# A change to a kernel

A Trainium2 kernel in raw Bass for eight cores. Each change is traced through the code before it is run; then its result is given, and at the end why.

## The inputs

From the reference program:

~~~python
kernel_name = 'mk_xattn_ffn_d2_seqx_r8_f94c9b'
~~~

The reference program's inputs, by name, type and shape, before any split over the cores:

~~~text
x: float32 [128, 64, 128]
ctx_1024: float32 [128, 64, 128]
L0_xattn_Wq: float32 [128, 512]
L0_xattn_Wk: float32 [128, 512]
L0_xattn_Wv: float32 [128, 512]
L0_xattn_Wo: float32 [512, 128]
L0_xattn_bo: float32 [128]
L0_ffn_scale: float32 [128]
L0_ffn_gate_w: float32 [16, 128]
L0_ffn_gate_b: float32 [16]
L0_ffn_mlp1_w: float32 [16, 256, 128]
L0_ffn_mlp1_b: float32 [16, 256]
L0_ffn_mlp2_w: float32 [16, 128, 128]
L0_ffn_mlp2_b: float32 [16, 128]
L1_xattn_Wq: float32 [128, 128]
L1_xattn_Wk: float32 [128, 128]
L1_xattn_Wv: float32 [128, 128]
L1_xattn_Wo: float32 [128, 128]
L1_xattn_bo: float32 [128]
L1_ffn_choice: float32 [8, 128]
L1_ffn_W1: float32 [8, 128, 512]
L1_ffn_W2: float32 [8, 512, 128]
~~~

## The kernel

This version passes the check below. Parts that the changes do not touch are left out, as marked.

~~~python
from contextlib import ExitStack
import concourse.bass as bass
from concourse import mybir
F32 = mybir.dt.float32
F32R = mybir.dt.float32r
U32 = mybir.dt.uint32
I32 = mybir.dt.int32
ALU = mybir.AluOpType
ACT = mybir.ActivationFunctionType
AX = mybir.AxisListType
CORES = 8
TILES = 2
P = 128
D = 128
SEQ = 64
TILE = 512
SUBS = TILE // P
ROWS = TILE // SEQ
H0, DH0 = 8, 64
H1, DH1 = 16, 8
HB = H1 // 2
E0, K0 = 16, 4
E1, K1, F1 = 8, 2, 512
C1 = F1 // P
BIASED = 3
BLOCKS = (TILE * K1 - P) // P + E1
SLOTS = BLOCKS * P
PER_EXPERT = TILE // P
GROUP = 4
GROUPS = -(-BLOCKS // GROUP)
RING = 6
EPS = 1e-5
ALPHA, LIMIT = 1.702, 7.0
LOW = -3.0e38
PACK = {}
# ... lines 36 to 39 left out
PACK_WIDTH = sum(w for _, w in PACK.values())
ROW_WIDTH = 2 * D + E0
def first_keys(t):
    steps = [("ctx_split", 0), ("combine", 0), ("combine", 1)] if t == 0 else []
    steps += [("ln_stats", 1), ("k0", 0), ("k0", 1), ("ln_apply", 1)]
    for j in range(2, H0):
        steps += [("k0", j)]
        if j == 3:
            steps += [("T", 1)]
        if (j, t) == (5, 0):
            steps += [("w10", 0)]
        if j >= 4:
            steps += [("v0", j - 4)]
    return steps
def first_scores(t):
    steps = []
    for j in range(SUBS + 3):
        if j < SUBS:
            steps += [("S0", j), ("exp0", j), ("v0", 4 + j)]
        if 0 <= j - 1 < SUBS:
            steps += [("norm0", j - 1)]
        if 0 <= j - 2 < SUBS:
            steps += [("PT0", j - 2)]
        if 0 <= j - 3 < SUBS:
            steps += [("PV0", j - 3)]
    return steps
def first_routes(t):
    late = [("w20", 0)] if t == 0 else []
    steps = [("res0", 0), ("ln_stats", 2)] + late + [("ln_apply", 2), ("T", 2), ("gate", 0), ("route_a", 0),
                                                     ("route_b", 0), ("route_c", 0)]
    return steps
def first_experts():
    steps = []
    for e in range(E0 + 3):
        if 0 <= e - 3:
            steps += [("acc0", e - 3)]
        if e - 3 == BIASED - 1:
            steps += [("rT", 0)]
        if e < E0:
            steps += [("h0", e)]
        if 0 <= e - 1 < E0:
            steps += [("s0", e - 1)]
        if 0 <= e - 2 < E0:
            steps += [("y0", e - 2)]
        if e - 3 == BIASED - 1:
            steps += [("rb", 0)]
    return steps
def second_keys():
    return [("k1", 0), ("v1", 0), ("v1", 1)]
def second_scores():
    steps = [("ln_stats", 3), ("ln_apply", 3), ("T", 3), ("q1", 0)]
    for j in range(SUBS + 3):
        if j < SUBS:
            steps += [("S1", j), ("exp1", j)]
        if 0 <= j - 1 < SUBS:
            steps += [("norm1", j - 1)]
        if 0 <= j - 2 < SUBS:
            steps += [("PT1", j - 2)]
        if 0 <= j - 3 < SUBS:
            steps += [("PV1", j - 3)]
    return steps
def second_routes():
    return [("oT", 0), ("wo", 0), ("res1", 0), ("ln_stats", 4), ("ln_apply", 4), ("T", 4), ("gate", 1),
            ("route_a", 1), ("route_b", 1), ("rank", 0), ("place", 0), ("scatter", 0), ("route_c", 1), ("share", 0)]
def second_experts():
    steps = [("fetch", b) for b in range(RING)] + [("turn", 0)]
    for b in range(BLOCKS + 2):
        if b < BLOCKS:
            steps += [("h1", b)]
        if 0 <= b - 1 < BLOCKS:
            steps += [("s1", b - 1)]
        if 0 <= b - 2:
            steps += [("y1", b - 2)]
            if b - 2 + RING < BLOCKS:
                steps += [("fetch", b - 2 + RING)]
            if (b - 2) % GROUP == GROUP - 1 or b - 2 == BLOCKS - 1:
                steps += [("put", (b - 2) // GROUP)]
        if b % GROUP == 1 and b // GROUP + 1 < GROUPS:
            steps += [("turn", b // GROUP + 1)]
    return steps + [("get", s) for s in range(SUBS)] + [("acc1", s) for s in range(SUBS)] + [("store", 0)]
def of(t, steps):
    return [(name, j, t) for name, j in steps]
def braid(x, y):
    out, n = [], 0
    for i, step in enumerate(x):
        out.append(step)
        upto = n if step[0] == "gate" else len(y) * (i + 1) // len(x)
        out += y[n:upto]
        n = upto
    return out
ATTENTION = (of(0, first_keys(0)) + of(1, [("ctx_split", 0)]) + of(0, first_scores(0))
# ... lines 131 to 134 left out
EXPERTS = [step for experts in (first_experts(), second_experts()) for t in range(TILES) for step in of(t, experts)]
BEHIND = "00000000000000000000000000000000000000000000000000000022200000000904340051100030014310000031000055300823143040324232020060311027002040000000100010100130001042322360452240143024026600"
def woven():
    steps, left = [], list(EXPERTS)
    for step, digit in zip(ATTENTION, BEHIND):
        n = int(digit, 36)
        steps += [step] + left[:n]
        left = left[n:]
    return steps + left
SCHEDULE = woven()
TURNS = [s for s in first_experts() if s[0] in ("h0", "y0")]
BLOCK_TURNS = [s for s in second_experts() if s[0] in ("turn", "h1")]
def last_of_group(b):
    return min(b - b % GROUP + GROUP, BLOCKS) - 1
def banks_of(name, j, t=0):
    if (name, j) in TURNS:
        return [5 + TURNS.index((name, j)) % 3]
    if name in ("rT", "rb"):
        return banks_of("y0", BIASED - 1)
    if name == "k0":
        return [j % 2]
    if name == "v0":
        return [2 + j % 2]
    if name == "v1":
        return [2 + j]
    if name in ("k1", "q1", "gate", "rank", "oT"):
        return [0]
    if name == "wo":
        return [1]
    if name == "T":
        return [4]
    if name == "S0":
        return [j % 2]
    if name == "PT0":
        return [2 + j % 2]
    if name == "S1":
        return [0, 1]
    if name == "PT1":
        return [2, 3]
    if name in ("PV0", "PV1"):
        return [4] if j == SUBS - 1 else []
    if name in ("turn", "h1"):
        n = BLOCK_TURNS.index((name, j))
        return [(5, 6, 3)[n % 3]] if t else [5 + n % 2]
    if name == "y1":
        return [(7, 2)[j // GROUP % 2] if t else 7] if j == last_of_group(j) else []
    return []
USES = {b: [s for s in SCHEDULE if b in banks_of(*s)] for b in range(8)}
def use(bank, name, j, t):
    return USES[bank].index((name, j, t)) + 1
ROUTE_STEPS = 8
def build_program(nc, x, ctxT, qk0, vo0, pack, rows, b20, w10T, w20T, w11, w21, out):
    with ExitStack() as ctx:
        def sb(name, shape, dt=F32):
            return ctx.enter_context(nc.sbuf_tensor(name, shape, dt))
        def sem(name):
            return ctx.enter_context(nc.semaphore(name))
        def per_tile(name, shape, dt=F32):
            return [sb(f"{name}_{t}", shape, dt) for t in range(TILES)]
        def sems(name):
            return [sem(f"{name}_{t}") for t in range(TILES)]
        A_hi = sb("A_hi", [P, H0, D], F32R)
        A_lo = sb("A_lo", [P, H0, D], F32R)
# ... lines 198 to 205 left out
        def weight(name):
            at, width = PACK[name]
            return packed[:, at:at + width]
# ... lines 209 to 212 left out
        ident = sb("ident", [P, P])
        minus_half = sb("minus_half", [P, 2, SUBS])
        ones = sb("ones", [P, P])
        earlier = sb("earlier", [P, P])
        zeros = sb("zeros", [P, D])
        above = sb("above", [P, PER_EXPERT])
        before = sb("before", [P, E1, E1 * PER_EXPERT])
        block_at = sb("block_at", [P, BLOCKS])
        row_at = sb("row_at", [P, 1])
        band = sb("band", [P, HB])
        bands = sb("bands", [P, H1])
        ctx_t = per_tile("ctx_t", [P, TILE])
        x_in = per_tile("x_in", [P, SUBS, D])
        x1 = per_tile("x1", [P, SUBS, D])
        x3 = per_tile("x3", [P, SUBS, D])
        acc = x_in
        z = per_tile("z", [P, SUBS, D])
        zT = per_tile("zT", [P, TILE])
        st = per_tile("st", [P, SUBS, 6])
        mv = per_tile("mv", [P, SUBS, 2])
        vv = per_tile("vv", [P, 2, SUBS])
        rs = per_tile("rs", [P, 2, SUBS])
# ... lines 235 to 254 left out
        summed = per_tile("summed", [P, E1, E1 * PER_EXPERT])
        base = per_tile("base", [P, E1])
        pos = per_tile("pos", [P, SUBS, E1])
        p8 = per_tile("p8", [P, SUBS, 8])
        slot = per_tile("slot", [P, SUBS * K1], U32)
        passed = per_tile("passed", [P, BLOCKS, E1 - 1])
        owner = per_tile("owner", [P, BLOCKS])
# ... lines 262 to 268 left out
        tz = sb("tz", [P, SUBS, D])
# ... lines 270 to 275 left out
        xT0 = sb("xT0", [P, SLOTS])
# ... lines 277 to 281 left out
        g0, s0, th1, s1 = work[:, 0:3, :], work[:, 3:6, :], work[:, 6:8, :], work[:, 8:12, :]
        raw10 = work[:, 0:4, :]
        kp_flat = kp[:, :, :].rearrange("p h n -> p (h n)")
        half = H0 * D
        a_flat = [a[:, :, :].rearrange("p h d -> p (h d)").bitcast(F32) for a in (A_hi, A_lo)]
        xb = [[a_flat[P * b // half][:, P * b % half:P * b % half + P] for b in range(BLOCKS)],
              [kp_flat[:, P * b:P * b + P] for b in range(BLOCKS)]]
        xb_group = [[a_flat[TILE * g // half][:, TILE * g % half:TILE * g % half + TILE] for g in range(GROUPS)],
                    [kp_flat[:, TILE * g:TILE * g + TILE] for g in range(GROUPS)]]
        xT = [xT0[:, :], kp_flat[:, SLOTS:2 * SLOTS]]
        y_rows = xT
        picked = [v[:, 0:SUBS * K1 * D] for v in xT]
        slots_in = [nc.dram_tensor(f"slots_in_{t}", [SLOTS, D], F32, kind="Internal").ap() for t in range(TILES)]
        w12 = nc.dram_tensor("w12", [P * E1, 2 * F1], F32, kind="Internal").ap()
        slots_out = [nc.dram_tensor(f"slots_out_{t}", [SLOTS, D], F32, kind="Internal").ap() for t in range(TILES)]
        ps01 = ctx.enter_context(nc.psum_tensor("ps01", [P, 2, TILE], F32))
        ps23 = ctx.enter_context(nc.psum_tensor("ps23", [P, 2, TILE], F32))
        ps4 = ctx.enter_context(nc.psum_tensor("ps4", [P, TILE], F32))
        ps56 = ctx.enter_context(nc.psum_tensor("ps56", [P, 2, TILE], F32))
        ps7 = ctx.enter_context(nc.psum_tensor("ps7", [P, TILE], F32))
        BANK = [ps01[:, 0, :], ps01[:, 1, :], ps23[:, 0, :], ps23[:, 1, :], ps4[:, :],
                ps56[:, 0, :], ps56[:, 1, :], ps7[:, :]]
        full = [sem(f"full{b}") for b in range(8)]
        free = [sem(f"free{b}") for b in range(8)]
        loaded = {n: sem(f"loaded_{n}") for n in ("qk0", "vo0", "pack", "rows", "b20", "w10", "w20")}
        x_loaded, ctx_loaded, stored = sems("x_loaded"), sems("ctx_loaded"), sem("stored")
        pool_drained = sem("pool_drained")
        waited_apart = sem("waited_apart")
        consts = sem("consts")
        prep_products = sem("prep_products")
# ... lines 312 to 315 left out
        zeroed = sem("zeroed")
# ... lines 317 to 321 left out
        scattered = sems("scattered")
        block_loaded = [[sem(f"block_loaded_{t}_{g}") for g in range(GROUPS)] for t in range(TILES)]
        fetched = [sem(f"fetched_{i}") for i in range(RING)]
        y1_done = sem("y1_done")
        share_step = sems("share_step")
        put_done = sems("put_done")
        get_done = [[sem(f"get_done_{t}_{s}") for s in range(SUBS)] for t in range(TILES)]
        acc_step = sems("acc_step")
        banding = sem("banding")
        bn_done = sems("bn_done")
        var_ready = sems("var_ready")
        rstd_ready = sems("rstd_ready")
        z_ready = sems("z_ready")
        z2_ready = sems("z2_ready")
# ... lines 336 to 351 left out
        th1_ready = sems("th1_ready")
        def wait_full(eng, b, name, j, t):
            eng.wait_ge(full[b], use(b, name, j, t))
        def wait_emptied(eng, b, name, j, t):
            eng.wait_ge(free[b], use(b, name, j, t))
        def wait_free(eng, b, name, j, t):
            if use(b, name, j, t) > 1:
                eng.wait_ge(free[b], use(b, name, j, t) - 1)
        def wait_y1_done(eng, n):
            t, j = n // BLOCKS, n % BLOCKS
            if j == last_of_group(j):
                wait_full(eng, banks_of("y1", j, t)[0], "y1", j, t)
            else:
                eng.wait_ge(y1_done, (BLOCKS - GROUPS) * t + j - j // GROUP + 1)
        def wait_apart(eng, s, value):
            eng.wait_ge(s, value)
            eng.sem_inc(waited_apart, 1)
        def probabilities(eng, j, t):
            e = ex0[:, j, :].rearrange("p (h m) -> p h m", h=H0)
            eng.wait_ge(inv_done[t], j + 1)
            eng.tensor_tensor(e, e, ri[t][:, j, :].unsqueeze(2).to_broadcast([P, H0, SEQ]),
                              ALU.mult).then_inc(prob_ready[t], 1)
        block = ctx.enter_context(nc.Block())
        @block.sync
        def _(sp):
            sp.dma_start(ex[:, 0, :], qk0).then_inc(loaded["qk0"], 16)
            sp.dma_start(ctx_t[0][:, :], ctxT[0]).then_inc(ctx_loaded[0], 16)
            sp.dma_start(x_in[0][:, :, :], x[0]).then_inc(x_loaded[0], 16)
            sp.dma_start(pt[:, 0, :], vo0).then_inc(loaded["vo0"], 16)
            sp.dma_start(rows_b[:, :], rows.broadcast_to([P, ROW_WIDTH])).then_inc(loaded["rows"], 16)
            sp.dma_start(raw10, w10T).then_inc(loaded["w10"], 16)
            sp.dma_start(ctx_t[1][:, :], ctxT[1]).then_inc(ctx_loaded[1], 16)
            sp.dma_start(x_in[1][:, :, :], x[1]).then_inc(x_loaded[1], 16)
            sp.dma_start(packed[:, :], pack).then_inc(loaded["pack"], 16)
            sp.dma_start(b2r[:, :], b20).then_inc(loaded["b20"], 16)
            sp.dma_start(w20[:, :, :], w20T).then_inc(loaded["w20"], 16)
            sp.dma_start(w12[:, 0:F1], w11.rearrange("p e f -> (p e) f")).then_inc(joined, 16)
            sp.dma_start(w12[:, F1:2 * F1].rearrange("(p e) n -> p e n", e=E1),
                         w21.rearrange("p (e c) d -> p e (c d)", c=C1)).then_inc(joined, 16)
            sp.wait_ge(consts, 1)
            for t in range(TILES):
                sp.dma_start(slots_in[t].rearrange("(b p) d -> p b d", p=P),
                             zeros[:, :].unsqueeze(1).to_broadcast([P, BLOCKS, D])).then_inc(zeroed, 16)
            for name, j, t in SCHEDULE:
                if name == "scatter":
                    sp.wait_ge(scattered[t], 16 * SUBS * K1)
                    for g in range(GROUPS):
                        n = min(GROUP, BLOCKS - GROUP * g)
                        rows_in = slots_in[t][TILE * g:TILE * g + P * n, :].rearrange("(b p) d -> p b d", p=P)
                        sp.dma_start(xb_group[t][g][:, 0:P * n].rearrange("p (b d) -> p b d", d=D),
                                     rows_in).then_inc(block_loaded[t][g], 16)
                elif name == "put":
                    b = min(GROUP * j + GROUP, BLOCKS) - 1
                    wait_emptied(sp, banks_of("y1", b, t)[0], "y1", b, t)
                    rows_out = slots_out[t][TILE * j:P * b + P, :].rearrange("(b p) d -> p b d", p=P)
                    sp.dma_start(rows_out, y_rows[t][:, TILE * j:P * b + P].rearrange("p (b d) -> p b d", d=D)
                                 ).then_inc(put_done[t], 16)
                elif name == "store":
                    sp.wait_ge(acc_step[t], SUBS * K1)
                    sp.dma_start(out[t], acc[t][:, :, :]).then_inc(stored, 16)
            sp.wait_ge(stored, 16 * TILES)
        @block.tensor
        def _(pe):
            def mm3(dst, l_hi, l_lo, r_hi, r_lo):
                pe.matmul(dst, l_hi, r_lo, start=True, stop=False)
                pe.matmul(dst, l_lo, r_hi, start=False, stop=False)
                return pe.matmul(dst, l_hi, r_hi, start=False, stop=True)
            for name, j, t in SCHEDULE:
# ... lines 420 to 431 left out
                elif name == "k0":
# ... lines 433 to 436 left out
                    wait_free(pe, b, name, j, t)
                    mm3(BANK[b], A_hi[:, j, :], A_lo[:, j, :], op_hi[:, :], op_lo[:, :]).then_inc(full[b], 1)
                elif name == "v0":
                    if j == 0:
# ... lines 441 to 445 left out
                    pe.matmul(BANK[b][0:SEQ, :], seq, Cw[:, 0, :, :], start=True, stop=True)
                    pe.matmul(BANK[b][SEQ:P, :], seq, Cw[:, 1, :, :], start=True, stop=True).then_inc(full[b], 1)
                elif name == "k1":
                    if t == 0:
                        pe.wait_ge(loaded["pack"], 16)
                    wait_free(pe, 0, name, j, t)
                    pe.matmul(BANK[0], wk1, ctx_t[t][:, :], start=True, stop=True).then_inc(full[0], 1)
                elif name == "T":
                    if t == 0 and j == 1:
                        pe.wait_ge(consts, 1)
                    pe.wait_ge(z_ready[t], j)
                    wait_free(pe, b, name, j, t)
                    src = tz if j == 2 else z[t]
                    for s in range(SUBS):
                        mm = pe.transpose(BANK[b][:, P * s:P * s + P], src[:, s, :], ident[:, :])
                    mm.then_inc(full[b], 1)
                elif name == "S0":
                    if j == 0:
                        wait_emptied(pe, 4, "T", 1, t)
                        wait_emptied(pe, 1, "k0", H0 - 1, t)
                    wait_free(pe, b, name, j, t)
                    for r in range(2):
# ... lines 468 to 477 left out
                elif name == "PV0":
                    wait_emptied(pe, 2 + j % 2, "PT0", j, t)
                    if j == 0:
                        wait_emptied(pe, banks_of("v0", ROWS - 1)[0], "v0", ROWS - 1, t)
                        wait_free(pe, 4, name, SUBS - 1, t)
                    for i in range(H0 // 2):
# ... lines 484 to 607 left out
                elif name == "turn":
                    pe.wait_ge(block_loaded[t][j], 16)
                    wait_free(pe, b, name, j, t)
                    for i in range(min(GROUP, BLOCKS - GROUP * j)):
                        mm = pe.transpose(BANK[b][:, P * i:P * i + P], xb[t][GROUP * j + i], ident[:, :])
                    mm.then_inc(full[b], 1)
                elif name == "h1":
                    if j % GROUP == 0:
                        wait_emptied(pe, banks_of("turn", j // GROUP, t)[0], "turn", j // GROUP, t)
                    n = BLOCKS * t + j
                    pe.wait_ge(fetched[n % RING], 16 * (n // RING + 1))
# ... lines 619 to 621 left out
                                       xT[t][:, P * j:P * j + P], start=True, stop=True, skip_group_check=True)
                    mm.then_inc(full[b], 1)
                elif name == "y1":
                    hb, last = banks_of("h1", j, t)[0], last_of_group(j)
                    yb = banks_of(name, last, t)[0]
                    wait_emptied(pe, hb, "h1", j, t)
                    if j % GROUP == 0:
                        wait_free(pe, yb, name, last, t)
                    n = BLOCKS * t + j
                    for c in range(C1):
                        mm = pe.matmul(BANK[yb][:, P * (j % GROUP):P * (j % GROUP) + P],
                                       s1[:, j % 4, P * c:P * c + P], w12_at[:, n % RING, F1 + D * c:F1 + D * c + D],
                                       start=(c == 0), stop=(c == C1 - 1), skip_group_check=True)
                    mm.then_inc(full[yb] if j == last else y1_done, 1)
        @block.scalar
        def _(act):
            def copy_out(b, dst, name, j, t, **how):
                wait_full(act, b, name, j, t)
                act.activation(dst, BANK[b], ACT.Copy, **how).then_inc(free[b], 1)
            for name, j, t in SCHEDULE:
                banks = banks_of(name, j, t)
# ... lines 643 to 702 left out
                elif name == "h0":
                    wait_emptied(act, b, name, j, t)
                    if j >= 3:
                        wait_full(act, banks_of("y0", j - 3)[0], "y0", j - 3, t)
                    act.activation(s0[:, j % 3, :], g0[:, j % 3, :], ACT.Tanh,
                                   scale=ALPHA / 2).then_inc(tanh_done[t], 1)
# ... lines 709 to 716 left out
                elif name == "h1":
                    if j >= 2:
                        wait_emptied(act, banks_of(name, j - 2, t)[0], name, j - 2, t)
                    wait_full(act, b, name, j, t)
                    act.activation(th1[:, j % 2, :], BANK[b], ACT.Tanh, scale=0.5).then_inc(th1_ready[t], 1)
# ... lines 722 to 725 left out
        def _(dve):
            def row_max(b, name, j, t):
                wait_full(dve, b, name, j, t)
                m = mx[t][:, j % 2, HB * b:HB * b + HB] if name == "S1" else mx0[t][:, j, :]
                dve.tensor_reduce(m, BANK[b].rearrange("p (h m) -> p h m", h=8), AX.X, ALU.max,
                                  negate=True).then_inc(max_done[t], 1)
            def layer_norm(dst, src, kind, t):
                for s in range(SUBS):
                    ins = dve.tensor_scalar(dst[:, s, :], src[:, s, :], mv[t][:, s, 0:1], rs[t][:, kind, s:s + 1],
                                            ALU.subtract, ALU.mult)
                return ins
            def part_wv1():
                dve.wait_ge(loaded["pack"], 16)
                for r in range(2):
                    pairs = wv1[:, r, :].rearrange("p (i r d) -> p i r d", r=2, d=DH1)
                    ins = dve.memset(pairs[:, :, 1 - r, :], 0.0)
                ins.then_inc(prep_v, 1)
            def mark_bands():
                dve.wait_ge(consts, 1)
                dve.tensor_reduce(bands[:, :], ident[:, :].rearrange("p (h d) -> p h d", d=DH1), AX.X,
                                  ALU.add).then_inc(banding, 1)
                dve.wait_ge(banding, 1)
                dve.tensor_tensor(band[:, :], bands[:, 0:HB], bands[:, HB:H1], ALU.add).then_inc(banding, 1)
            for name, j, t in SCHEDULE:
                banks = banks_of(name, j, t)
# ... lines 751 to 757 left out
                elif name == "v0":
                    wait_full(dve, b, name, j, t)
                    dve.tensor_copy(vp[:, j, :], BANK[b]).then_inc(free[b], 1)
                elif name == "ln_stats":
                    src = x_in[t] if j == 1 else x1[t] if j < 4 else x3[t]
# ... lines 763 to 766 left out
                    elif j == 3:
                        wait_emptied(dve, banks_of("y0", E0 - 1)[0], "y0", E0 - 1, t)
                    else:
                        wait_emptied(dve, 1, "wo", 0, t)
                    for s in range(SUBS):
                        ins = dve.bn_stats(st[t][:, s, :], src[:, s, :])
                    ins.then_inc(bn_done[t], 1)
                    wait_apart(dve, bn_done[t], 2 * j - 1)
                    for s in range(SUBS):
                        ins = dve.bn_aggr(mv[t][:, s, :], st[t][:, s, :])
                    ins.then_inc(bn_done[t], 1)
                    dve.wait_ge(bn_done[t], 2 * j)
                    var = mv[t][:, :, 1]
                    ins = dve.tensor_scalar(vv[t][:, 0, :], var, EPS, None, ALU.add)
                    if j == 2:
                        ins = dve.tensor_scalar(vv[t][:, 1, :], var, 1.0 + EPS, EPS * EPS, ALU.mult, ALU.add)
                    ins.then_inc(var_ready[t], 1)
                elif name == "ln_apply":
                    src = x_in[t] if j == 1 else x1[t] if j < 4 else x3[t]
                    if j == 2:
                        dve.wait_ge(rstd_ready[t], j)
                        layer_norm(tz, src, 1, t).then_inc(z_ready[t], 1)
                    dve.wait_ge(rstd_ready[t], j)
                    if j == 3:
                        dve.wait_ge(x1z_ready[t], 1)
                    layer_norm(z[t], src, 0, t).then_inc(z2_ready[t] if j == 2 else z_ready[t], 1)
                elif name == "ctx_split":
                    dve.wait_ge(ctx_hi_done[t], 1)
                    dve.tensor_tensor(op_lo[:, :], ctx_t[t][:, :], op_hi[:, :].bitcast(F32),
# ... lines 796 to 802 left out
                elif name == "exp1":
# ... lines 804 to 806 left out
                    dve.tensor_tensor(ex1[j % 3][:, TILE:2 * TILE].rearrange("p (h m) -> p h m", h=HB),
                                      BANK[1].rearrange("p (h m) -> p h m", h=HB),
                                      mx[t][:, j % 2, HB:H1].unsqueeze(2).to_broadcast([P, HB, SEQ]),
                                      ALU.add).then_inc(free[1], 1)
                elif name == "norm0":
                    wait_emptied(dve, j % 2, "S0", j, t)
# ... lines 813 to 815 left out
                elif name == "norm1":
                    dve.wait_ge(exp_done[t], j + 1)
                    dve.tensor_reduce(sm[t][:, j % 2, :], ex1[j % 3].rearrange("p (h m) -> p h m", h=H1),
                                      AX.X, ALU.add).then_inc(sum_done[t], 1)
                    dve.wait_ge(sum_done[t], j + 1)
                    dve.reciprocal(ri1[t][:, j, :], sm[t][:, j % 2, :]).then_inc(inv_done[t], 1)
# ... lines 822 to 926 left out
                elif name == "place":
# ... lines 928 to 957 left out
                    dve.wait_ge(place_step[t], 6)
                    dve.tensor_reduce(owner[t][:, :], passed[t][:, :, :], AX.X, ALU.add).then_inc(place_step[t], 1)
                    dve.wait_ge(place_step[t], 7)
                    dve.tensor_scalar(rows_at[t][:, :], owner[t][:, :], row_at[:, 0:1], None,
                                      ALU.add).then_inc(owner_ready[t], 1)
                elif name == "share":
                    wide = [P, K1, SUBS, E1]
# ... lines 965 to 969 left out
                    dve.scalar_tensor_tensor(out=mine[t][:, :, :, :], in0=mine[t][:, :, :, :], scalar=0.5,
                                             in1=r1[t][:, :, :].unsqueeze(1).to_broadcast(wide), op0=ALU.mult,
                                             op1=ALU.mult).then_inc(share_step[t], 1)
                    dve.wait_ge(share_step[t], 2)
                    dve.tensor_reduce(share[t][:, :, :], mine[t][:, :, :, :], AX.X,
                                      ALU.add).then_inc(share_step[t], 1)
                elif name == "turn":
                    wait_full(dve, b, name, j, t)
                    n = P * min(GROUP, BLOCKS - GROUP * j)
                    dve.tensor_copy(xT[t][:, TILE * j:TILE * j + n], BANK[b][:, 0:n]).then_inc(free[b], 1)
                elif name == "put":
                    last = min(GROUP * j + GROUP, BLOCKS) - 1
                    yb = banks_of("y1", last, t)[0]
                    wait_full(dve, yb, "y1", last, t)
                    n = P * (last + 1 - GROUP * j)
                    dve.tensor_copy(y_rows[t][:, TILE * j:TILE * j + n], BANK[yb][:, 0:n]).then_inc(free[yb], 1)
                elif name == "acc1":
                    dve.wait_ge(get_done[t][j], 16 * K1)
                    if j == 0:
                        dve.wait_ge(share_step[t], 3)
                    for k in range(K1):
                        if k:
                            dve.wait_ge(acc_step[t], K1 * j + k)
                        at = D * (K1 * j + k)
                        dve.scalar_tensor_tensor(out=acc[t][:, j, :], in0=picked[t][:, at:at + D],
                                                 scalar=share[t][:, k, j:j + 1], in1=(acc if k else x3)[t][:, j, :],
                                                 op0=ALU.mult, op1=ALU.add).then_inc(acc_step[t], 1)
                elif t == 0 and (name, j) == ("PV0", SUBS - 1):
                    mark_bands()
                    part_wv1()
        @block.gpsimd
        def _(pool):
            pool.memset(ident[:, :], 0.0)
            pool.memset(minus_half[:, :, :], -0.5)
            pool.memset(ones[:, :], 1.0)
            pool.memset(earlier[:, :], 1.0)
            pool.memset(zeros[:, :], 0.0)
            pool.memset(before[:, :, :], float(P))
            for t in range(TILES):
                for gl, mt, n, k in ((gl0[t], mt0[t], E0, K0), (gl1[t], mt1[t], E1, K1)):
# ... lines 1010 to 1019 left out
            pool.iota(above[:, :], pattern=[[P, PER_EXPERT]], base=0, channel_multiplier=0,
                      allow_small_or_imprecise_dtypes=True)
            pool.iota(block_at[:, :], pattern=[[P, BLOCKS]], base=0, channel_multiplier=0,
                      allow_small_or_imprecise_dtypes=True)
            pool.iota(row_at[:, :], pattern=[[0, 1]], base=0, channel_multiplier=E1,
                      allow_small_or_imprecise_dtypes=True)
            pool.drain().then_inc(consts, 1)
            for name, j, t in SCHEDULE:
                if name == "ln_stats":
# ... lines 1029 to 1032 left out
                    if j in (1, 3):
# ... lines 1034 to 1036 left out
                        pool.tensor_tensor(dst[:, :, :], src[:, :, :], bo.unsqueeze(1).to_broadcast([P, SUBS, D]),
                                           ALU.add).then_inc(bias_added[t], 1)
                elif name == "w10":
                    pool.wait_ge(w10_hi_done, 1)
                    pool.tensor_tensor(w10_lo[:, :, :], raw10.rearrange("p a (b i) -> p (a b) i", i=P),
                                       w10_hi[:, :, :].bitcast(F32), ALU.subtract).then_inc(w10_split, 1)
                elif name == "scatter":
                    if t == 0:
                        pool.wait_ge(zeroed, 16 * TILES)
                    pool.wait_ge(z_ready[t], 4)
                    pool.wait_ge(slot_ready[t], 1)
                    for s in range(SUBS):
                        for k in range(K1):
                            at = slot[t][:, K1 * s + k:K1 * s + k + 1]
                            pool.indirect_dma_start(out=slots_in[t], out_offset=bass.IndirectOffsetOnAxis(ap=at, axis=0),
                                                    in_=z[t][:, s, :], in_offset=None).then_inc(scattered[t], 16)
                elif name == "fetch":
                    n = BLOCKS * t + j
                    if j == 0:
# ... lines 1056 to 1060 left out
                    pool.indirect_dma_start(out=w12_at[:, n % RING, :], out_offset=None, in_=w12,
                                            in_offset=bass.IndirectOffsetOnAxis(ap=rows_at[t][:, j:j + 1], axis=0)
                                            ).then_inc(fetched[n % RING], 16)
                elif name == "get":
                    if j == 0:
                        pool.wait_ge(put_done[t], 16 * GROUPS)
                    for k in range(K1):
                        at = slot[t][:, K1 * j + k:K1 * j + k + 1]
                        to = D * (K1 * j + k)
                        pool.indirect_dma_start(out=picked[t][:, to:to + D], out_offset=None, in_=slots_out[t],
                                                in_offset=bass.IndirectOffsetOnAxis(ap=at, axis=0)
                                                ).then_inc(get_done[t][j], 16)
                elif name == "norm0" and t == 1:
                    probabilities(pool, j, t)
                elif name == "ln_apply" and j == 2:
                    pool.wait_ge(z2_ready[t], 1)
                    pool.tensor_tensor(x1[t][:, :, :], x1[t][:, :, :], z[t][:, :, :],
                                       ALU.add).then_inc(x1z_ready[t], 1)
                elif name == "s0":
                    pool.wait_ge(th0_ready[t], j + 1)
                    pool.tensor_tensor(s0[:, j % 3, :], s0[:, j % 3, :], g0[:, j % 3, :],
                                       ALU.mult).then_inc(s0_ready[t], 1)
def kernel(**inputs):
    import numpy as _np
# ... lines 1085 to 1087 left out
    T = B * S // TILE
    def in_halves(w):
        return w.reshape(2, H0 // 2, DH0, Dm).transpose(0, 2, 1, 3).reshape(2 * DH0, H0 // 2 * Dm)
    def by_parity(w):
        return w.reshape(H0 // 2, 2, DH0, Dm).transpose(1, 2, 0, 3).reshape(2 * DH0, H0 // 2 * Dm)
# ... lines 1093 to 1113 left out
    args = {name: nc.dram_tensor(name, a.shape, mybir.dt.from_np(a.dtype), kind="ExternalInput").ap()
            for name, a in maps[0].items()}
    out = nc.dram_tensor("out", [per_core, P, SUBS, Dm], F32, kind="ExternalOutput").ap()
# ... lines 1117 to 1120 left out
~~~

## The check

Each version is built for the chip and then run in the instruction-level simulator with its race detector on. The run must end, and the outputs must be finite and agree with the reference within bounds. A version can fail by a data race, a semaphore race, a deadlock, NaN or inf, wrong values, a read of memory that it has not written, or a refusal by the build. The simulator fills memory that was never written with NaN and refuses most reads of bytes that still belong to an earlier tile.

## Change 1, to the kernel above

~~~diff
--- before.py
+++ after.py
@@ -29,6 +29,9 @@
 GROUP = 4
 GROUPS = -(-BLOCKS // GROUP)
 RING = 6
+PARTS = [(GROUP * g, min(GROUP, BLOCKS - GROUP * g)) for g in range(GROUPS - 1)]
+PARTS += [(GROUP * (GROUPS - 1), BLOCKS - GROUP * (GROUPS - 1) - 1), (BLOCKS - 1, 1)]
+SPARE = TILE * K1
 EPS = 1e-5
 ALPHA, LIMIT = 1.702, 7.0
 LOW = -3.0e38
@@ -112,11 +115,15 @@
             steps += [("y1", b - 2)]
             if b - 2 + RING < BLOCKS:
                 steps += [("fetch", b - 2 + RING)]
-            if (b - 2) % GROUP == GROUP - 1 or b - 2 == BLOCKS - 1:
-                steps += [("put", (b - 2) // GROUP)]
+            for n, (first, size) in enumerate(PARTS):
+                if first + size == b - 1:
+                    steps += [("put", n), ("send", n)]
         if b % GROUP == 1 and b // GROUP + 1 < GROUPS:
             steps += [("turn", b // GROUP + 1)]
-    return steps + [("get", s) for s in range(SUBS)] + [("acc1", s) for s in range(SUBS)] + [("store", 0)]
+        if b == GROUP * (GROUPS - 1) - 2:
+            steps += [("ids", 0)]
+    return steps + [("back", 0), ("back", 1), ("acc1", 0), ("acc1", 1), ("store", 0), ("acc1", 2), ("acc1", 3),
+                    ("store", 1)]
 def of(t, steps):
     return [(name, j, t) for name, j in steps]
 def braid(x, y):
@@ -144,8 +151,11 @@
 SCHEDULE = woven()
 TURNS = [s for s in first_experts() if s[0] in ("h0", "y0")]
 BLOCK_TURNS = [s for s in second_experts() if s[0] in ("turn", "h1")]
-def last_of_group(b):
-    return min(b - b % GROUP + GROUP, BLOCKS) - 1
+def part_of(b):
+    return next(n for n, (first, size) in enumerate(PARTS) if first <= b < first + size)
+def last_of_part(b):
+    first, size = PARTS[part_of(b)]
+    return first + size - 1
 def banks_of(name, j, t=0):
     if (name, j) in TURNS:
         return [5 + TURNS.index((name, j)) % 3]
@@ -177,7 +187,7 @@
         n = BLOCK_TURNS.index((name, j))
         return [(5, 6, 3)[n % 3]] if t else [5 + n % 2]
     if name == "y1":
-        return [(7, 2)[j // GROUP % 2] if t else 7] if j == last_of_group(j) else []
+        return [(7, 2)[part_of(j) % 2] if t else 7] if j == last_of_part(j) else []
     return []
 USES = {b: [s for s in SCHEDULE if b in banks_of(*s)] for b in range(8)}
 def use(bank, name, j, t):
@@ -214,11 +224,12 @@
         minus_half = sb("minus_half", [P, 2, SUBS])
         ones = sb("ones", [P, P])
         earlier = sb("earlier", [P, P])
-        zeros = sb("zeros", [P, D])
+        blank = sb("blank", [P, D + 2])
         above = sb("above", [P, PER_EXPERT])
         before = sb("before", [P, E1, E1 * PER_EXPERT])
         block_at = sb("block_at", [P, BLOCKS])
         row_at = sb("row_at", [P, 1])
+        own = sb("own", [P, BLOCKS])
         band = sb("band", [P, HB])
         bands = sb("bands", [P, H1])
         ctx_t = per_tile("ctx_t", [P, TILE])
@@ -227,6 +238,9 @@
         x3 = per_tile("x3", [P, SUBS, D])
         acc = x_in
         z = per_tile("z", [P, SUBS, D])
+        zx = per_tile("zx", [P, SUBS, D + 1 + 8])
+        xb0 = sb("xb0", [P, BLOCKS, D + 2])
+        ids = per_tile("ids", [P, BLOCKS], U32)
         zT = per_tile("zT", [P, TILE])
         st = per_tile("st", [P, SUBS, 6])
         mv = per_tile("mv", [P, SUBS, 2])
@@ -255,7 +269,8 @@
         summed = per_tile("summed", [P, E1, E1 * PER_EXPERT])
         base = per_tile("base", [P, E1])
         pos = per_tile("pos", [P, SUBS, E1])
-        p8 = per_tile("p8", [P, SUBS, 8])
+        p8 = [v[:, :, D + 1:D + 9] for v in zx]
+        second = per_tile("second", [P, BLOCKS])
         slot = per_tile("slot", [P, SUBS * K1], U32)
         passed = per_tile("passed", [P, BLOCKS, E1 - 1])
         owner = per_tile("owner", [P, BLOCKS])
@@ -282,18 +297,13 @@
         g0, s0, th1, s1 = work[:, 0:3, :], work[:, 3:6, :], work[:, 6:8, :], work[:, 8:12, :]
         raw10 = work[:, 0:4, :]
         kp_flat = kp[:, :, :].rearrange("p h n -> p (h n)")
-        half = H0 * D
-        a_flat = [a[:, :, :].rearrange("p h d -> p (h d)").bitcast(F32) for a in (A_hi, A_lo)]
-        xb = [[a_flat[P * b // half][:, P * b % half:P * b % half + P] for b in range(BLOCKS)],
-              [kp_flat[:, P * b:P * b + P] for b in range(BLOCKS)]]
-        xb_group = [[a_flat[TILE * g // half][:, TILE * g % half:TILE * g % half + TILE] for g in range(GROUPS)],
-                    [kp_flat[:, TILE * g:TILE * g + TILE] for g in range(GROUPS)]]
-        xT = [xT0[:, :], kp_flat[:, SLOTS:2 * SLOTS]]
+        xb = [xb0, kp_flat[:, 0:BLOCKS * (D + 2)].rearrange("p (b d) -> p b d", d=D + 2)]
+        xT = [xT0[:, :], kp_flat[:, H0 * TILE - SLOTS:H0 * TILE]]
         y_rows = xT
         picked = [v[:, 0:SUBS * K1 * D] for v in xT]
-        slots_in = [nc.dram_tensor(f"slots_in_{t}", [SLOTS, D], F32, kind="Internal").ap() for t in range(TILES)]
+        slots_in = [nc.dram_tensor(f"slots_in_{t}", [SLOTS, D + 2], F32, kind="Internal").ap() for t in range(TILES)]
         w12 = nc.dram_tensor("w12", [P * E1, 2 * F1], F32, kind="Internal").ap()
-        slots_out = [nc.dram_tensor(f"slots_out_{t}", [SLOTS, D], F32, kind="Internal").ap() for t in range(TILES)]
+        y_tok = [nc.dram_tensor(f"y_tok_{t}", [SPARE + 1, D], F32, kind="Internal").ap() for t in range(TILES)]
         ps01 = ctx.enter_context(nc.psum_tensor("ps01", [P, 2, TILE], F32))
         ps23 = ctx.enter_context(nc.psum_tensor("ps23", [P, 2, TILE], F32))
         ps4 = ctx.enter_context(nc.psum_tensor("ps4", [P, TILE], F32))
@@ -324,8 +334,9 @@
         fetched = [sem(f"fetched_{i}") for i in range(RING)]
         y1_done = sem("y1_done")
         share_step = sems("share_step")
-        put_done = sems("put_done")
-        get_done = [[sem(f"get_done_{t}_{s}") for s in range(SUBS)] for t in range(TILES)]
+        marked = sems("marked")
+        sent = sems("sent")
+        back_done = [[sem(f"back_done_{t}_{h}") for h in range(2)] for t in range(TILES)]
         acc_step = sems("acc_step")
         banding = sem("banding")
         bn_done = sems("bn_done")
@@ -359,10 +370,10 @@
                 eng.wait_ge(free[b], use(b, name, j, t) - 1)
         def wait_y1_done(eng, n):
             t, j = n // BLOCKS, n % BLOCKS
-            if j == last_of_group(j):
+            if j == last_of_part(j):
                 wait_full(eng, banks_of("y1", j, t)[0], "y1", j, t)
             else:
-                eng.wait_ge(y1_done, (BLOCKS - GROUPS) * t + j - j // GROUP + 1)
+                eng.wait_ge(y1_done, (BLOCKS - len(PARTS)) * t + j - part_of(j) + 1)
         def wait_apart(eng, s, value):
             eng.wait_ge(s, value)
             eng.sem_inc(waited_apart, 1)
@@ -391,25 +402,25 @@
             sp.wait_ge(consts, 1)
             for t in range(TILES):
                 sp.dma_start(slots_in[t].rearrange("(b p) d -> p b d", p=P),
-                             zeros[:, :].unsqueeze(1).to_broadcast([P, BLOCKS, D])).then_inc(zeroed, 16)
+                             blank[:, :].unsqueeze(1).to_broadcast([P, BLOCKS, D + 2])).then_inc(zeroed, 16)
             for name, j, t in SCHEDULE:
                 if name == "scatter":
                     sp.wait_ge(scattered[t], 16 * SUBS * K1)
                     for g in range(GROUPS):
                         n = min(GROUP, BLOCKS - GROUP * g)
                         rows_in = slots_in[t][TILE * g:TILE * g + P * n, :].rearrange("(b p) d -> p b d", p=P)
-                        sp.dma_start(xb_group[t][g][:, 0:P * n].rearrange("p (b d) -> p b d", d=D),
-                                     rows_in).then_inc(block_loaded[t][g], 16)
-                elif name == "put":
-                    b = min(GROUP * j + GROUP, BLOCKS) - 1
-                    wait_emptied(sp, banks_of("y1", b, t)[0], "y1", b, t)
-                    rows_out = slots_out[t][TILE * j:P * b + P, :].rearrange("(b p) d -> p b d", p=P)
-                    sp.dma_start(rows_out, y_rows[t][:, TILE * j:P * b + P].rearrange("p (b d) -> p b d", d=D)
-                                 ).then_inc(put_done[t], 16)
+                        sp.dma_start(xb[t][:, GROUP * g:GROUP * g + n, :], rows_in).then_inc(block_loaded[t][g], 16)
+                elif name == "back":
+                    if j == 0:
+                        sp.wait_ge(sent[t], 16 * BLOCKS)
+                    half = y_tok[t][TILE * j:TILE * j + TILE, :].rearrange("(s p k) d -> p s (k d)", p=P, k=K1)
+                    sp.dma_start(picked[t][:, TILE * j:TILE * j + TILE].rearrange("p (s n) -> p s n", s=SUBS // 2),
+                                 half).then_inc(back_done[t][j], 16)
                 elif name == "store":
-                    sp.wait_ge(acc_step[t], SUBS * K1)
-                    sp.dma_start(out[t], acc[t][:, :, :]).then_inc(stored, 16)
-            sp.wait_ge(stored, 16 * TILES)
+                    sp.wait_ge(acc_step[t], SUBS // 2 * K1 * (j + 1))
+                    half = slice(SUBS // 2 * j, SUBS // 2 * j + SUBS // 2)
+                    sp.dma_start(out[t][:, half, :], acc[t][:, half, :]).then_inc(stored, 16)
+            sp.wait_ge(stored, 32 * TILES)
         @block.tensor
         def _(pe):
             def mm3(dst, l_hi, l_lo, r_hi, r_lo):
@@ -455,9 +466,9 @@
                         pe.wait_ge(consts, 1)
                     pe.wait_ge(z_ready[t], j)
                     wait_free(pe, b, name, j, t)
-                    src = tz if j == 2 else z[t]
-                    for s in range(SUBS):
-                        mm = pe.transpose(BANK[b][:, P * s:P * s + P], src[:, s, :], ident[:, :])
+                    src = tz if j == 2 else zx[t] if j == 4 else z[t]
+                    for s in range(SUBS):
+                        mm = pe.transpose(BANK[b][:, P * s:P * s + P], src[:, s, 0:D], ident[:, :])
                     mm.then_inc(full[b], 1)
                 elif name == "S0":
                     if j == 0:
@@ -609,7 +620,7 @@
                     pe.wait_ge(block_loaded[t][j], 16)
                     wait_free(pe, b, name, j, t)
                     for i in range(min(GROUP, BLOCKS - GROUP * j)):
-                        mm = pe.transpose(BANK[b][:, P * i:P * i + P], xb[t][GROUP * j + i], ident[:, :])
+                        mm = pe.transpose(BANK[b][:, P * i:P * i + P], xb[t][:, GROUP * j + i, 0:D], ident[:, :])
                     mm.then_inc(full[b], 1)
                 elif name == "h1":
                     if j % GROUP == 0:
@@ -622,14 +633,15 @@
                                        xT[t][:, P * j:P * j + P], start=True, stop=True, skip_group_check=True)
                     mm.then_inc(full[b], 1)
                 elif name == "y1":
-                    hb, last = banks_of("h1", j, t)[0], last_of_group(j)
+                    hb, last = banks_of("h1", j, t)[0], last_of_part(j)
+                    first = PARTS[part_of(j)][0]
                     yb = banks_of(name, last, t)[0]
                     wait_emptied(pe, hb, "h1", j, t)
-                    if j % GROUP == 0:
+                    if j == first:
                         wait_free(pe, yb, name, last, t)
                     n = BLOCKS * t + j
                     for c in range(C1):
-                        mm = pe.matmul(BANK[yb][:, P * (j % GROUP):P * (j % GROUP) + P],
+                        mm = pe.matmul(BANK[yb][:, P * (j - first):P * (j - first) + P],
                                        s1[:, j % 4, P * c:P * c + P], w12_at[:, n % RING, F1 + D * c:F1 + D * c + D],
                                        start=(c == 0), stop=(c == C1 - 1), skip_group_check=True)
                     mm.then_inc(full[yb] if j == last else y1_done, 1)
@@ -731,7 +743,7 @@
                                   negate=True).then_inc(max_done[t], 1)
             def layer_norm(dst, src, kind, t):
                 for s in range(SUBS):
-                    ins = dve.tensor_scalar(dst[:, s, :], src[:, s, :], mv[t][:, s, 0:1], rs[t][:, kind, s:s + 1],
+                    ins = dve.tensor_scalar(dst[:, s, 0:D], src[:, s, :], mv[t][:, s, 0:1], rs[t][:, kind, s:s + 1],
                                             ALU.subtract, ALU.mult)
                 return ins
             def part_wv1():
@@ -789,7 +801,7 @@
                     dve.wait_ge(rstd_ready[t], j)
                     if j == 3:
                         dve.wait_ge(x1z_ready[t], 1)
-                    layer_norm(z[t], src, 0, t).then_inc(z2_ready[t] if j == 2 else z_ready[t], 1)
+                    layer_norm(zx[t] if j == 4 else z[t], src, 0, t).then_inc(z2_ready[t] if j == 2 else z_ready[t], 1)
                 elif name == "ctx_split":
                     dve.wait_ge(ctx_hi_done[t], 1)
                     dve.tensor_tensor(op_lo[:, :], ctx_t[t][:, :], op_hi[:, :].bitcast(F32),
@@ -978,13 +990,19 @@
                     n = P * min(GROUP, BLOCKS - GROUP * j)
                     dve.tensor_copy(xT[t][:, TILE * j:TILE * j + n], BANK[b][:, 0:n]).then_inc(free[b], 1)
                 elif name == "put":
-                    last = min(GROUP * j + GROUP, BLOCKS) - 1
-                    yb = banks_of("y1", last, t)[0]
-                    wait_full(dve, yb, "y1", last, t)
-                    n = P * (last + 1 - GROUP * j)
-                    dve.tensor_copy(y_rows[t][:, TILE * j:TILE * j + n], BANK[yb][:, 0:n]).then_inc(free[yb], 1)
+                    first, n = PARTS[j]
+                    yb = banks_of("y1", first + n - 1, t)[0]
+                    wait_full(dve, yb, "y1", first + n - 1, t)
+                    dve.tensor_copy(y_rows[t][:, P * first:P * first + P * n],
+                                    BANK[yb][:, 0:P * n]).then_inc(free[yb], 1)
+                elif name == "ids":
+                    for g in range(GROUPS):
+                        dve.wait_ge(block_loaded[t][g], 16)
+                    dve.tensor_tensor(second[t][:, :], xb[t][:, :, D + 1], own[:, :], ALU.is_gt).then_inc(marked[t], 1)
+                    dve.wait_ge(marked[t], 1)
+                    dve.tensor_tensor(ids[t][:, :], xb[t][:, :, D], second[t][:, :], ALU.add).then_inc(marked[t], 1)
                 elif name == "acc1":
-                    dve.wait_ge(get_done[t][j], 16 * K1)
+                    dve.wait_ge(back_done[t][j // 2], 16)
                     if j == 0:
                         dve.wait_ge(share_step[t], 3)
                     for k in range(K1):
@@ -1003,7 +1021,9 @@
             pool.memset(minus_half[:, :, :], -0.5)
             pool.memset(ones[:, :], 1.0)
             pool.memset(earlier[:, :], 1.0)
-            pool.memset(zeros[:, :], 0.0)
+            pool.memset(blank[:, 0:D], 0.0)
+            pool.memset(blank[:, D:D + 1], float(SPARE))
+            pool.memset(blank[:, D + 1:D + 2], 0.0)
             pool.memset(before[:, :, :], float(P))
             for t in range(TILES):
                 for gl, mt, n, k in ((gl0[t], mt0[t], E0, K0), (gl1[t], mt1[t], E1, K1)):
@@ -1020,6 +1040,11 @@
             pool.iota(above[:, :], pattern=[[P, PER_EXPERT]], base=0, channel_multiplier=0,
                       allow_small_or_imprecise_dtypes=True)
             pool.iota(block_at[:, :], pattern=[[P, BLOCKS]], base=0, channel_multiplier=0,
+                      allow_small_or_imprecise_dtypes=True)
+            for t in range(TILES):
+                pool.iota(zx[t][:, :, D], pattern=[[K1 * P, SUBS]], base=0, channel_multiplier=K1,
+                          allow_small_or_imprecise_dtypes=True)
+            pool.iota(own[:, :], pattern=[[P, BLOCKS]], base=1, channel_multiplier=1,
                       allow_small_or_imprecise_dtypes=True)
             pool.iota(row_at[:, :], pattern=[[0, 1]], base=0, channel_multiplier=E1,
                       allow_small_or_imprecise_dtypes=True)
@@ -1049,7 +1074,7 @@
                         for k in range(K1):
                             at = slot[t][:, K1 * s + k:K1 * s + k + 1]
                             pool.indirect_dma_start(out=slots_in[t], out_offset=bass.IndirectOffsetOnAxis(ap=at, axis=0),
-                                                    in_=z[t][:, s, :], in_offset=None).then_inc(scattered[t], 16)
+                                                    in_=zx[t][:, s, 0:D + 2], in_offset=None).then_inc(scattered[t], 16)
                 elif name == "fetch":
                     n = BLOCKS * t + j
                     if j == 0:
@@ -1061,15 +1086,17 @@
                     pool.indirect_dma_start(out=w12_at[:, n % RING, :], out_offset=None, in_=w12,
                                             in_offset=bass.IndirectOffsetOnAxis(ap=rows_at[t][:, j:j + 1], axis=0)
                                             ).then_inc(fetched[n % RING], 16)
-                elif name == "get":
+                elif name == "send":
+                    first, n = PARTS[j]
                     if j == 0:
-                        pool.wait_ge(put_done[t], 16 * GROUPS)
-                    for k in range(K1):
-                        at = slot[t][:, K1 * j + k:K1 * j + k + 1]
-                        to = D * (K1 * j + k)
-                        pool.indirect_dma_start(out=picked[t][:, to:to + D], out_offset=None, in_=slots_out[t],
-                                                in_offset=bass.IndirectOffsetOnAxis(ap=at, axis=0)
-                                                ).then_inc(get_done[t][j], 16)
+                        pool.wait_ge(marked[t], 2)
+                    yb = banks_of("y1", first + n - 1, t)[0]
+                    wait_emptied(pool, yb, "y1", first + n - 1, t)
+                    for b in range(first, first + n):
+                        at = ids[t][:, b:b + 1]
+                        pool.indirect_dma_start(out=y_tok[t], out_offset=bass.IndirectOffsetOnAxis(ap=at, axis=0),
+                                                in_=y_rows[t][:, P * b:P * b + P],
+                                                in_offset=None).then_inc(sent[t], 16)
                 elif name == "norm0" and t == 1:
                     probabilities(pool, j, t)
                 elif name == "ln_apply" and j == 2:
~~~

### Trace

1. The diff, hunk by hunk.
- Constants: `PARTS`, `SPARE`. BLOCKS = (1024-128)//128 + 8 = 15 and GROUPS = 4, so PARTS = (0,4), (4,4), (8,4), (12,2), (14,1), and SPARE = 1024.
- `second_experts`: `put`/`send` follow each part, `ids` comes at b = 10, and the tail is `back`, `acc1` and two `store` steps.
- `part_of`/`last_of_part`; `banks_of("y1")` is now per part (bank 7, or 7 and 2 for t=1).
- SBUF: `blank`, `own`, `zx`, `xb0`, `ids`, `second`; `p8` becomes a view of `zx`. `xb`, `xT[1]`, `slots_in` (130 wide) and `y_tok` (1025 rows) change.
- Semaphores: `marked`, `sent`, `back_done` replace `put_done`, `get_done`; `wait_y1_done` counts parts.
- SP: blank fill, group loads, `back`, half stores.
- PE: `T` 4 reads `zx`, `turn` reads `xb`, `y1` columns are relative to the part.
- DVE: `layer_norm` writes 0:D, `put` is per part, `ids` is new, `acc1` waits on `back_done`.
- Pool: memsets, iotas, scatter from `zx`, and `send` in place of `get`.

2. y1 banks and counts. For t=0 every part uses bank 7; `wait_free` is taken at `j == first`: 0, 4, 8, 12, 14. Part 4 (block 14) waits until part 3 has been copied out. Non-last blocks per tile number 15-5 = 10. For j=5, j - part_of(j) + 1 = 5-1+1 = 5: blocks 0,1,2,4,5 have incremented `y1_done`. For j=13 the block is last and uses `full`. The formula agrees.

3. SBUF views. `xb[1]` covers kp_flat columns 0..1950. `xT[1]` starts at 8·512-1920 = 2176. No overlap. The group load `xb[t][:, 12:15, :]` has shape [128,3,130], matching `rows_in` of 3·128 rows.

4. Who writes the new bytes? `zx` column D comes from `pool.iota(zx[t][:, :, D], pattern=[[K1 * P, SUBS]], ..., channel_multiplier=K1)`: 256s + 2p, the row of the token's first choice. It precedes `pool.drain()`. Columns 0:D come from `layer_norm(zx[t] if j == 4 ...)`; column D+1 is the first column of `p8`, whose writer is in the left-out part of `place`. `own` is base 1 plus p plus 128b, and `blank` has three memsets. `back` reads y_tok rows 0..1023 only, matching 2·token + k.

5. Which waits gate the sends? Pool: `if j == 0: pool.wait_ge(marked[t], 2)`. `marked` is raised only by DVE at `ids`. Positions within second_experts (1-based): fetches 1-6, turn 0 at 7, b=0 ends at 8, b=1 at 11, b=2 at 15, b=3 at 19, b=4 at 23. b=5 holds h1 24, s1 25, y1 26, fetch 9 at 27, put 0 at 28, send 0 at 29, turn 2 at 30. b=6, 7, 8 end at 34, 38, 42. b=9 holds 43-49 (send 1 at 48, turn 3 at 49). b=10 holds h1 50, s1 51, y1 52, fetch 14 at 53, ids 54.
So Pool stops at position 29 until DVE reaches 54.

6. Do the held fetches alone close a cycle? After send 0 Pool holds fetches 10 to 14. PE's `h1` 10 (position 50) waits `fetched` for block 10 and stops. Fetch 9 went out at 27. DVE before ids has s1 9, presumably the emptying of h1 9; the DVE lines for it are left out. PE h1 9, y1 7 and turn 3 all precede h1 10, so DVE need not wait on h1 10 if its work is at the `s1` step. For a tile without other steps in between this chain can proceed.

7. Tile 0 does have other steps in between, through `woven()`. `BEHIND` is unchanged though EXPERTS has grown. first_experts has 16·4 + 2 = 66 steps, so tile 0's second experts begin after 132. Summing BEHIND: 222 gives 6, 9 gives 15, 434 gives 26, 511 gives 33, 3 gives 36, 1431 gives 45, 31 gives 49, 553 gives 62, the run `8231430403242320200603110270020400...` brings 131, `1000101001300010` brings 139, then 4,2,3,2,2,3,6 bring 161. The rest is `0452240143024026600`, 19 digits.
161 = 132 + 29: send 0 of tile 0 is emitted exactly there, before the last 19 attention steps.

8. Which attention steps are those? The lines composing the end of ATTENTION are left out. The final 38 digits fit second_scores (24) plus second_routes (14) of tile 1, and tile 0's fetches, which need tile 0's `place`, begin just around there. Tile 1's second_routes as the last 14 steps gives, from the end: share 0, route_c 0, scatter 6, place 6, rank 2, route_b 0, route_a 4, gate 2, T 0, ln_apply(4) 3, ln_stats(4) 4, res1 1, wo 0, oT 4.
Cumulative sums after 161: 0, 4 (165), 5 (170), 2, 2 (174), 4 (178), 0, 1 (179), 4 (183, ln_stats 4), 3 (186, ln_apply 4). ids is 132 + 54 = 186, the last step behind ln_apply(4) of tile 1. All engines walk this one SCHEDULE in order.

9. Does DVE need Pool between? DVE at ln_apply(4, t=1) runs `dve.wait_ge(rstd_ready[t], j)`, value 4. DVE's own ln_stats, printed to its end, raises only `bn_done` and `var_ready`, so another engine makes `rs`. Pool has an `if name == "ln_stats":` branch with four left-out lines ahead of `if j in (1, 3):`, and Pool memsets `minus_half` [P, 2, SUBS], the shape of `vv` and `rs`. This points to Pool raising variances to -0.5 there for every j and incrementing `rstd_ready`. The increment itself is unseen.
On that reading the chain closes:
- Pool waits at send 0 (tile 0) for `marked[0]` ≥ 2.
- DVE raises it at ids, behind ln_apply(4, tile 1).
- ln_apply waits for `rstd_ready[1]` ≥ 4.
- Pool's ln_stats(4, tile 1) stands behind send 0 in Pool's stream.
The Trainium skill's architecture page gives each engine its own instruction stream joined only through semaphores, and the PSUM page calls the GpSimd queue strict FIFO, so Pool's later step cannot overtake. No data can alter this order.

10. Remaining places. Padding slots all send to row 1024, possibly several unordered DMAs writing that row; in tile 0 those sends stand behind the same stop. `acc1` waits `back_done[t][j // 2]` ≥ 16, one load per half; `stored` totals 16·2·2 = 64 = 32·TILES. `is_gt` and the add into U32 `ids` are ordinary DVE operands in one start quadrant.

11. Weighing. Banks, counts and new bytes hold. The certain-on-every-schedule fault is Pool's wait for `marked` placed 25 expert steps ahead of `ids`, with tile 1's ln_stats(4)/ln_apply(4) between. It rests on the inference that Pool produces `rstd_ready`. Possible DRAM overlaps on the spare row come later. The forecast is a deadlock.

Verdict before the run: it deadlocks (chance of passing: 14 in 100).

### Result

The version deadlocked.

~~~text
DeadlockException: Deadlock detected!
simulate(): machine quiescent with 5 timeline(s) still parked — deadlock:
  Core 0: PL waits for DVE, DVE waits for PL.
  Core 0: PL is stuck at I-3233 (EventSemaphore, just before kernel.py:1097): marked_0 (Sem165) is 0 and must be >= 2. DVE I-2896 (TensorTensor, kernel.py:1001) would add 1, but comes 9 instructions after I-2887, where DVE is stuck; 1 more instruction would add to it.
  Core 0: DVE is stuck at I-2887 (EventSemaphore, just before kernel.py:746): rstd_ready_1 (Sem181) is 3 and must be >= 4. PL I-3256 (TensorTensor, kernel.py:1056) would add 1, but comes 23 instructions after I-3233, where PL is stuck.
  Core 0: SP is stuck at I-67 (EventSemaphore, just before kernel.py:412): scattered_1 (Sem147) is 0 and must be >= 128. PL I-3281 (DMACopy, kernel.py:1076) would add 16, but comes 48 instructions after I-3233, where PL is stuck; 7 more instructions would add to it.
  Core 0: ACT is stuck at I-2049 (EventSemaphore, just before kernel.py:733): full5 (Sem105) is 29 and must be >= 30. PE I-1270 (Matmult, kernel.py:632) would add 1, but comes 5 instructions after I-1265, where PE is stuck; 9 more instructions would add to it.
  Core 0: PE is stuck at I-1265 (EventSemaphore, just before kernel.py:632): fetched_4 (Sem160) is 16 and must be >= 32. PL I-3245 (DMACopy, kernel.py:1086) would add 16, but comes 12 instructions after I-3233, where PL is stuck; 3 more instructions would add to it.
~~~

## Trying a fix

Steps 5 and 9 found it: Pool I-3233 awaits `marked_0` 2, DVE I-2887 awaits `rstd_ready_1` 4, which Pool I-3256 would raise. Every `send` needs an earlier `ids`; moving that step to the end of b = 4 serves both tiles and keeps the early sends.

~~~diff
--- before.py
+++ after.py
@@ -121,5 +121,5 @@
         if b % GROUP == 1 and b // GROUP + 1 < GROUPS:
             steps += [("turn", b // GROUP + 1)]
-        if b == GROUP * (GROUPS - 1) - 2:
+        if b == GROUP:
             steps += [("ids", 0)]
     return steps + [("back", 0), ("back", 1), ("acc1", 0), ("acc1", 1), ("store", 0), ("acc1", 2), ("acc1", 3),
~~~

`ids` now precedes `send` 0, which comes at b = 5. Its own waits are for the four group loads, all issued by SP at the earlier `scatter` step, so the cycle opens. Step totals and bank orders stay; later steps shift by one place. The risks are faults the deadlock hid: several sends writing row `SPARE` with no order between them, which the detector may report, and left-out readers of `p8` or `z`. Chance of passing: 72 in 100.

The patched version failed with a data race.

~~~text
RaceCondition: Single-core race (core 0)
WRITE(y_tok_0) without proper synchronization with prior op WRITE(y_tok_0) that updates sent_0 to 16, but this WRITE only waited on sent_0 >= 0. Both are SDMA packets (numbered per (queue, engine) ring, over the whole run, in the order their producers registered them): prior is packets on SWDGE queue 0 (qPoolDynamic) engines 8,9,10,11,12,13,14,15 (#18 on engine 0); current is packets on SWDGE queue 0 (qPoolDynamic) engines 8,9,10,11,12,13,14,15 (#19 on engine 0): the two DMAs spray these bytes over their engines differently (or the simulator does not know which engine moves which byte of one o [cut]
[cut]
~~~

### A second try, on top of the first

The deadlock is gone, and a race that it hid now shows; the trace's step 10 had seen it as possible. The cut message names two writes of `y_tok_0` on queue 0, the later having waited on `sent_0` only for 0. Real tokens send to 2·token + k, one row per slot below 1024. `blank` gives every padding slot the same value, `SPARE`. Of 1920 slots 1024 hold tokens, so 896 write row 1024, from DMAs that Pool issues with no wait on `sent` between them. The overlapping scatters into distinct rows of `slots_in` passed, so the shared row is the likely clash. This repair gives each padding slot its own row, which also removes repeats within one DMA. `xb0` can hold this fill, 1024 + 128b + p, since its first load follows `zeroed` through `scattered`.

~~~diff
--- before.py
+++ after.py
@@ -225,5 +225,4 @@
         ones = sb("ones", [P, P])
         earlier = sb("earlier", [P, P])
-        blank = sb("blank", [P, D + 2])
         above = sb("above", [P, PER_EXPERT])
         before = sb("before", [P, E1, E1 * PER_EXPERT])
@@ -304,5 +303,5 @@
         slots_in = [nc.dram_tensor(f"slots_in_{t}", [SLOTS, D + 2], F32, kind="Internal").ap() for t in range(TILES)]
         w12 = nc.dram_tensor("w12", [P * E1, 2 * F1], F32, kind="Internal").ap()
-        y_tok = [nc.dram_tensor(f"y_tok_{t}", [SPARE + 1, D], F32, kind="Internal").ap() for t in range(TILES)]
+        y_tok = [nc.dram_tensor(f"y_tok_{t}", [SPARE + SLOTS, D], F32, kind="Internal").ap() for t in range(TILES)]
         ps01 = ctx.enter_context(nc.psum_tensor("ps01", [P, 2, TILE], F32))
         ps23 = ctx.enter_context(nc.psum_tensor("ps23", [P, 2, TILE], F32))
@@ -403,5 +402,5 @@
             for t in range(TILES):
                 sp.dma_start(slots_in[t].rearrange("(b p) d -> p b d", p=P),
-                             blank[:, :].unsqueeze(1).to_broadcast([P, BLOCKS, D + 2])).then_inc(zeroed, 16)
+                             xb0[:, :, :]).then_inc(zeroed, 16)
             for name, j, t in SCHEDULE:
                 if name == "scatter":
@@ -1022,7 +1021,8 @@
             pool.memset(ones[:, :], 1.0)
             pool.memset(earlier[:, :], 1.0)
-            pool.memset(blank[:, 0:D], 0.0)
-            pool.memset(blank[:, D:D + 1], float(SPARE))
-            pool.memset(blank[:, D + 1:D + 2], 0.0)
+            pool.memset(xb0[:, :, 0:D], 0.0)
+            pool.memset(xb0[:, :, D + 1:D + 2], 0.0)
+            pool.iota(xb0[:, :, D], pattern=[[P, BLOCKS]], base=SPARE, channel_multiplier=1,
+                      allow_small_or_imprecise_dtypes=True)
             pool.memset(before[:, :, :], float(P))
             for t in range(TILES):
~~~

Padding ids run from 1024 to 2943, all distinct and inside the 2944 rows, while `second` stays 0 for them. Real ids stay below 1024, so no two sends share a row and no wait is needed between them. The fill of `xb0` comes before `consts`, and its reuse waits through `zeroed` and `scattered`. The remaining risk is the unseen base of `p8`, on which `own` and the distinctness of real ids depend. Chance of passing: 82 in 100.

The patched version passed the check.

The run confirms both repairs together under the check; the patched version was not run on a chip. It cures both faults: `ids` precedes every `send`, and padding slots share no row. It gives up the single spare row, growing each `y_tok` by 1919 rows, and the latitude of a later `ids`: DVE now waits for all four group loads before the b = 5 steps. The base of `p8` rests on left-out lines. The first try said that later steps shift by one place; only the expert steps between the new and the old place of `ids` do.

## Why change 1 failed

Engines run their streams in order and only semaphores join them, as the code and the first message show. So no cycle can close if every wait counts increments from earlier steps of the one `SCHEDULE`, or from earlier work of its own step. Before the change Pool's `get` waited for `put_done`, raised after `put` steps that precede it.

A chip would hang too, since the architecture page of the Trainium skill gives each engine its own instruction stream, synchronised only through semaphores, and no data alters these waits.

The second rule is that two DMAs may not write the same bytes unless the first is known to be complete when the second is issued: a write after an earlier write is not ordered even within one ring, and nothing is ordered across engines. Before the change the scatters wrote rows by `slot`, each slot at most once and after the zero fill that `zeroed` orders, while `put` wrote separate ranges of `slots_out`. `back` reads only rows 0 to 1023, so the clash on row 1024 left the output values alone, but the writes were still unordered.

The trace in hindsight. Step 9 decided the first fault, with steps 5, 7 and 8 placing `ids` behind tile 1's `ln_apply`. Step 9 has a false statement: DVE's `ln_stats` does not raise only `bn_done` and `var_ready`, since its call to `wait_apart` also raises `waited_apart`, and four of its lines are left out. The chain does not turn on this. Step 3 is off by one: `xb[1]` covers columns 0 to 1949, and its finding of no overlap stands.

Two points that the verdict needed rested on left-out lines: the tail of `ATTENTION` in step 8, and Pool as producer of `rstd_ready` in step 9, which the trace marked as an inference. The first message bears out both in effect.

Step 10 raised the doubt about several sends writing row 1024. The first run never got past the first `send` wait, so it could not test this. The second run reported two unordered writes of `y_tok_0`, and the patched version, which changes the padding rows, passed.

To carry over. When a change adds a wait on an in-order engine, find the step of the shared schedule that raises the semaphore, and check every wait the raising engine meets before it, including steps that a weaver lays between, for a producer queued behind the new wait, directly or through further engines. A dump row that nobody reads still needs its writes ordered or kept apart.
